# A change to a kernel

A Trainium2 kernel in raw Bass. Each change is traced through the code before it is run; then its result is given, and at the end why.

## The inputs

From the reference program:

~~~python
kernel_name = 'mk_gnn_resnorm_d1_gnn_r8_98109c'
_drawn_inputs = setup_inputs
def setup_inputs(seed: int=0):
    np.random.seed(seed)
    _w = jnp.asarray
    def _rec_inputs():
        import jax
        import jax.numpy as jnp
        _gk = jax.random.key(seed)
        x = -8.776e-05 + 1 * jax.random.normal(jax.random.fold_in(_gk, 1), (12500, 128), jnp.float32)
        src = jax.random.randint(jax.random.fold_in(_gk, 2), (400000,), 0, 12500, jnp.int32)
        dst = jnp.minimum((12500 * jax.random.uniform(jax.random.fold_in(_gk, 3), (400000,)) ** 2.0).astype(jnp.int32), 99999)
        _o = jnp.argsort(dst, stable=True)
        src = src[_o]
        dst = dst[_o]
        edge_weight = jax.random.uniform(jax.random.fold_in(_gk, 12), (400000,), jnp.float32, 0.0, 12)
        return (x, src, dst, edge_weight)
    x, src, dst, edge_weight = _rec_inputs()
    def _L0_gnn_setup():
        import jax, jax.numpy as jnp
        import numpy as np
        import math
        N_ATOMS = 5000
        HIDDEN = 128
        NUM_RBF = 50
        CUTOFF = 10.0
        N_EDGES = 80000
        key = jax.random.key(seed)
        ks = jax.random.split(key, 12)
        s = lambda fan_in: 1.0 / np.sqrt(fan_in)
        inp = {'h': jax.random.normal(ks[0], (N_ATOMS, HIDDEN), dtype=jnp.float32), 'edge_index': jax.random.randint(ks[1], (2, N_EDGES), 0, N_ATOMS, dtype=jnp.int64), 'distances': jax.random.uniform(ks[2], (N_EDGES,), dtype=jnp.float32) * 12.0, 'fw1': jax.random.uniform(ks[3], (NUM_RBF, HIDDEN), jnp.float32, -s(NUM_RBF), s(NUM_RBF)), 'fb1': jnp.zeros((HIDDEN,), jnp.float32), 'fw2': jax.random.uniform(ks[4], (HIDDEN, HIDDEN), jnp.float32, -s(HIDDEN), s(HIDDEN)), 'fb2': jnp.zeros((HIDDEN,), jnp.float32), 'pw': jax.random.uniform(ks[5], (HIDDEN, HIDDEN), jnp.float32, -s(HIDDEN), s(HIDDEN)), 'pb': jnp.zeros((HIDDEN,), jnp.float32), 'mw1': jax.random.uniform(ks[6], (HIDDEN, HIDDEN), jnp.float32, -s(HIDDEN), s(HIDDEN)), 'mb1': jnp.zeros((HIDDEN,), jnp.float32), 'mw2': jax.random.uniform(ks[7], (HIDDEN, HIDDEN), jnp.float32, -s(HIDDEN), s(HIDDEN)), 'mb2': jnp.zeros((HIDDEN,), jnp.float32)}
        return inp
    _L0_gnn_all = _L0_gnn_setup()
    _L0_gnn_in = {k: v for k, v in _L0_gnn_all.items() if k in ('fw1', 'fb1', 'fw2', 'fb2', 'pw', 'pb', 'mw1', 'mb1', 'mw2', 'mb2')}
    del _L0_gnn_all
    return {'x': x, 'src': src, 'dst': dst, 'edge_weight': edge_weight, 'L0_gnn_fw1': _L0_gnn_in['fw1'], 'L0_gnn_fb1': _L0_gnn_in['fb1'], 'L0_gnn_fw2': _L0_gnn_in['fw2'], 'L0_gnn_fb2': _L0_gnn_in['fb2'], 'L0_gnn_pw': _L0_gnn_in['pw'], 'L0_gnn_pb': _L0_gnn_in['pb'], 'L0_gnn_mw1': _L0_gnn_in['mw1'], 'L0_gnn_mb1': _L0_gnn_in['mb1'], 'L0_gnn_mw2': _L0_gnn_in['mw2'], 'L0_gnn_mb2': _L0_gnn_in['mb2']}
def setup_inputs(seed=0):
    import zlib
    import numpy as np
    out = dict(_drawn_inputs(seed))
    spreads = {'L0_gnn_fb1': (0.0, 0.8),
     'L0_gnn_fb2': (0.0, 0.346),
     'L0_gnn_pb': (0.0, 0.432),
     'L0_gnn_mb1': (0.0, 0.512),
     'L0_gnn_mb2': (0.0, 0.1)}
    factors = {'edge_weight': 4.688, 'L0_gnn_fw1': 8.0, 'L0_gnn_fw2': 7.36, 'L0_gnn_pw': 3.245}
    for name, (base, spread) in spreads.items():
        noise = np.random.default_rng([zlib.crc32(name.encode()), seed]).standard_normal(out[name].shape)
        drawn = base * np.exp(spread * noise) if base else spread * noise
        out[name] = jnp.asarray(drawn.astype(out[name].dtype))
    for name, factor in factors.items():
        out[name] = (out[name] * factor).astype(out[name].dtype)
    return out
~~~

## The kernel

This version passes the check below. Parts that the changes do not touch are left out, as marked.

~~~python
import math
from contextlib import ExitStack
import concourse.bass as bass
from concourse import mybir
F32, I32, BF16 = mybir.dt.float32, mybir.dt.int32, mybir.dt.bfloat16
ALU, ACT, AX = mybir.AluOpType, mybir.ActivationFunctionType, mybir.AxisListType
NODES, HIDDEN, EDGES = 12500, 128, 400000
RBF, CUTOFF, EPS = 50, 10.0, 1e-5
WIDTH = CUTOFF / RBF * 0.5
P = 128
EDGE_COLS = 625
ROWS = EDGES // EDGE_COLS
GROUPS = ROWS // P
BLOCKS = -(-EDGE_COLS // P)
ROW_SLOTS = BLOCKS * P
# ... lines 16 to 20 left out
MACRO = 4
WINDOW = 192
WINDOW1 = 64
ORDER = (0, 2, 1, 3)
UNIT = 4 * MACRO
MACROS = P // MACRO
UNITS = P // UNIT
# ... lines 28 to 30 left out
EXTRA_TILES = ROWS * (BLOCKS - 1)
EXTRA_GROUPS = EXTRA_TILES // P
ALL_TILES = ROWS * BLOCKS
ALL_GROUPS = ALL_TILES // P
NODE_TILE = 125
# ... lines 36 to 41 stand in the diff
    ctx = ExitStack()
    with ctx:
        def sb(name, shape, dtype=F32):
            return ctx.enter_context(nc.sbuf_tensor(name, shape, dtype))
        def sem(name):
            return ctx.enter_context(nc.semaphore(name))
        proj = nc.dram_tensor("proj_rows", (NODES, HIDDEN), F32).ap()
        dist_tiles = nc.dram_tensor("dist_tiles", (ALL_TILES + 1, P), F32).ap()
        ids_tiles = nc.dram_tensor("ids_tiles", (ALL_TILES + 1, P), I32).ap()
        extra_dist = nc.dram_tensor("extra_dist", (EXTRA_TILES, P), F32).ap()
# ... lines 52 to 59 left out
        before = sb("before", [P, P])
        all_ones = sb("all_ones", [P, P])
        iota_i = sb("iota_i", [P, ROW_SLOTS], I32)
        iota_f = sb("iota_f", [P, ROW_SLOTS])
# ... lines 64 to 86 left out
        ones_cols = sb("ones_cols", [P, EDGE_COLS])
        counts = sb("counts", [P, GROUPS])
        row_dist = sb("row_dist", [P, P])
        row_ids = sb("row_ids", [P, P], I32)
# ... lines 91 to 100 left out
        src_next = sb("src_next", [P, P], I32)
        dst_next = sb("dst_next", [P, P])
        cut_next = sb("cut_next", [P, P])
        src_now = sb("src_now", [P, P], I32)
        dst_now = sb("dst_now", [P, P])
        cut_now = sb("cut_now", [P, P])
        farthest = sb("farthest", [P, 2])
# ... lines 108 to 111 left out
        act_t = sb("act_t", [P, 2, 512])
        gathered = sb("gathered", [P, 2 * UNIT, P])
        message = sb("message", [P, 2, 512])
        member = sb("member", [P, 2, MACRO, WINDOW])
# ... lines 116 to 129 stand in the diff
        beyond = sb("beyond", [P, 2])
        dst_left = sb("dst_left", [P, MACRO])
        x_ring = sb("x_ring", [NODE_TILE, RING, 512])
# ... lines 133 to 145 left out
        ps_misc = bank("ps_misc")
# ... lines 147 to 149 left out
        const_built = sem("const_built")
        pool_step = sem("pool_step")
        dve_step = sem("dve_step")
# ... lines 153 to 165 left out
        empty_stored = sem("empty_stored")
        class Pass:
            def __init__(self, name):
# ... lines 169 to 183 left out
                self.added = sem(name + "_added")
        main = Pass("main")
        extra = Pass("extra")
        general = Pass("general")
        extra_flagged = sem("extra_flagged")
        extra_counted = sem("extra_counted")
        n_extra_ready = sem("n_extra_ready")
        chosen_ready = sem("chosen_ready")
        chosen_used = sem("chosen_used")
        list_ready = sem("list_ready")
        extra_step = sem("extra_step")
        extra_rows_loaded = sem("extra_rows_loaded")
        extra_dist_stored = sem("extra_dist_stored")
# ... lines 197 to 205 stand in the diff
        agg_done = sem("agg_done")
        node_step = sem("node_step")
        node_h = sem("node_h")
# ... lines 209 to 214 left out
        x_again = [sem(f"x_again{i}") for i in range(RING)]
        out_stored = [sem(f"out_stored{i}") for i in range(RING)]
        paused = sem("paused")
        def wait_apart(engine, semaphore, value):
            engine.wait_ge(semaphore, value)
            engine.sem_inc(paused, 1)
        block = ctx.enter_context(nc.Block())
        @block.sync
        def _(sp):
            def load_edges(g):
                if not isinstance(g, int) or g > 0:
                    sp.wait_ge(main.rows_ready, g)
                sp.dma_start(dist[:, 0:EDGE_COLS], edge_rows[0][bass.ds(g * P, P), :]).then_inc(edges_loaded, 16)
                sp.dma_start(src_in[:, :], edge_rows[1][bass.ds(g * P, P), :]).then_inc(edges_loaded, 16)
                sp.dma_start(dst_in[:, :], edge_rows[2][bass.ds(g * P, P), :]).then_inc(edges_loaded, 16)
            def store_rows(g):
                sp.wait_ge(compacted, g + 1)
# ... lines 232 to 238 stand in the diff
            sp.dma_start(fw2_sb[:, :], fw2).then_inc(weights_loaded, 16)
            sp.dma_start(mw2_sb[:, :], mw2).then_inc(weights_loaded, 16)
            for i, b in enumerate((fb2, pb, mb2, mb1)):
# ... lines 242 to 248 left out
            for part in range(3):
                sp.dma_start(bias_lanes[part:part + 1, :, :], bias_parts[0:1, part, :, :]).then_inc(bias_placed, 16)
            def load_x(i, sems, slot):
                sp.dma_start(x_ring[:, slot, :].rearrange("p (j f) -> p j f", f=P),
                             x_nodes[:, bass.ds(i * CHUNK, CHUNK), :]).then_inc(sems[slot], 16)
# ... lines 254 to 264 left out
            for slot in range(RING):
                sp.wait_ge(proj_stored[slot], 16 * len(range(slot, CHUNKS, RING)))
            sp.sem_inc(proj_table, 1)
            def load_unit(tiles, stride_rows, unit, parity, loaded):
                rows = tiles[bass.ds(unit * (UNIT * stride_rows), UNIT * stride_rows), :]
                for half in range(2):
                    v = rows.rearrange("(k h b) s -> h b k s", h=2, b=stride_rows)[half, 0]
# ... lines 272 to 277 stand in the diff
                for q in range(UNITS):
                    unit = g * UNITS + q
                    if not (isinstance(unit, int) and unit < 2):
                        sp.wait_ge(main.squared, unit)
# ... lines 282 to 284 left out
                if next_edges:
                    load_edges(g + 2)
            group(0, False, True)
# ... lines 288 to 316 stand in the diff
                    sp.dma_start(row_ids[:, :], ids_tiles[bass.ds(k * P, P), :]).then_inc(general_rows_loaded, 16)
# ... lines 318 to 331 stand in the diff
                  .then_inc(out_stored[i % RING], 16)
            for slot in range(RING):
                sp.wait_ge(out_stored[slot], 16 * len(range(slot, CHUNKS, RING)))
        @block.gpsimd
        def _(pool):
            n = [0]
            def step(ins):
                n[0] += 1
                ins.then_inc(pool_step, 1)
                pool.wait_ge(pool_step, n[0])
            step(nc.gpsimd.memset(fw1_halves[:, :, :], 0.0))
            pool.sem_inc(fw1_cleared, 1)
# ... lines 344 to 365 left out
            pool.sem_inc(const_built, 1)
            pool.wait_ge(proj_table, 1)
            def gather_tile(table, c, slot, done):
                nc.gpsimd.indirect_dma_start(
                    out=gathered[:, slot, :], out_offset=None, in_=proj,
                    in_offset=bass.IndirectOffsetOnAxis(ap=table[:, c:c + 1], axis=0)).then_inc(done, 16)
            def gather_unit(p, unit, parity, first):
                pool.wait_ge(p.index_ready, unit + 1)
                for j in range(MACRO):
                    if not first:
                        wait_apart(pool, p.msg_ready, unit * MACRO + (j - 7))
                    for t in range(MACRO):
                        c = MACRO * j + ORDER[t]
                        gather_tile(index[:, parity, :], c, UNIT * parity + MACRO * j + t,
# ... lines 380 to 413 stand in the diff
                        wait_apart(pool, general_slots_free, k * UNITS + (q + 1))
                        for j in range(MACRO):
                            for t in range(MACRO):
                                gather_tile(src_now, UNIT * q + MACRO * j + ORDER[t], MACRO * j + t,
                                            general.gathered[j])
            for i in range(CHUNKS):
# ... lines 420 to 426 left out
                pool.sem_inc(node_scaled, 1)
        @block.scalar
        def _(act):
# ... lines 430 to 455 left out
            def silu(p, macro, parity):
                act.wait_ge(p.h_ready, macro + 1)
                nc.scalar.activation(act_t[:, parity, :], ps_h[parity][:, :], ACT.Silu).then_inc(p.act_ready, 1)
# ... lines 459 to 464 left out
            radial(main, 0, 0)
            with act.Fori(0, GROUPS * UNITS - 2, 2) as u:
                pair(u, False)
# ... lines 468 to 480 stand in the diff
                with act.Fori(0, ALL_GROUPS * UNITS) as u:
                    act.wait_ge(general.dist_loaded[0], 32 * (u + 1))
                    radial(general, u, 0, wait=False)
# ... lines 484 to 499 left out
        def _(pe):
# ... lines 501 to 528 left out
            def turn_rows(p, k):
                pe.wait_ge(p.rows_ready, k + 1)
                for c, t in enumerate((row_src, row_dst, row_cut)):
                    nc.tensor.transpose(ps_rows[:, c * P:(c + 1) * P], t[:, :], ident[:, :])
                nc.tensor.transpose(ps_rows[0:1, 3 * P:4 * P], row_min[:, :], ident[:, :]).then_inc(p.turned, 1)
            def spread_base(p, k, windows):
                pe.wait_ge(p.base_ready, k + 1)
                nc.tensor.matmul(ps_misc[:, 0:windows], ones_row[0:1, :], base_f[0:1, 0:windows],
                                 start=True, stop=True).then_inc(p.base_spread, 1)
            def first_layer(p, n, units):
                pe.wait_ge(p.rbf_ready, units)
                for half in range(2):
                    last = nc.tensor.matmul(ps_h[n % 2][:, 256 * half:256 * half + 256], fw1_halves[:, half, :],
                                            rbf[:, (n // MACRO) % 2, n % MACRO, :], start=True, stop=True)
                last.then_inc(p.h_ready, 1)
            def second_layer(p, macro, n):
# ... lines 545 to 547 left out
                for t in range(MACRO):
                    last = nc.tensor.matmul(ps_w[n % 2][:, t * P:(t + 1) * P], act_t[:, n % 2, t * P:(t + 1) * P],
                                            fw2_sb[:, :], start=False, stop=True, skip_group_check=True)
                last.then_inc(p.w_ready, 1)
            def sum_shared(p, macro, n, bank_wait):
                pe.wait_ge(p.msg_ready, macro + 1)
                if bank_wait is not None:
                    pe.wait_ge(p.added, bank_wait + 1)
                for t in range(MACRO):
# ... lines 557 to 562 stand in the diff
                for n in range(MACROS):
                    if n + 1 < MACROS or not last:
                        first_layer(main, n + 1, unit + ((n + 1) // MACRO + 1))
                    second_layer(main, at + n, n)
                    if n >= 1:
                        sum_shared(main, at + (n - 1), n - 1, at if n == 1 else at + (n - 2) if n >= 3 else None)
                    if n == 28 and not last:
# ... lines 570 to 575 stand in the diff
            spread_base(main, 0, MACROS)
            first_layer(main, 0, 1)
            with pe.Fori(0, GROUPS - 1) as g:
                group(g, False)
            group(GROUPS - 1, True)
            def sum_single(p, macro, n, bank_wait):
                pe.wait_ge(p.msg_ready, macro + 1)
                pe.wait_ge(p.added, bank_wait + 1)
                for t in range(MACRO):
                    last = nc.tensor.matmul(ps_sum[n % 2][:, WINDOW1 * t:WINDOW1 * (t + 1)],
# ... lines 586 to 623 stand in the diff
                with pe.Fori(0, ALL_GROUPS) as k:
                    turn_rows(general, k)
                    for q in range(UNITS):
                        for j in range(MACRO):
# ... lines 628 to 630 left out
                            wait_apart(pe, general.msg_ready, macro + 1)
                            with pe.Fori(0, ALL_WINDOWS) as w:
                                pe.wait_ge(wide_members, macro * ALL_WINDOWS + w + 1)
                                for t in range(MACRO):
                                    last = nc.tensor.matmul(
# ... lines 636 to 665 left out
        def _(dve):
            at = {"n": 0, "base": 0, "sem": dve_step}
            def step(ins):
                at["n"] += 1
                ins.then_inc(at["sem"], 1)
            def settle():
                dve.wait_ge(at["sem"], at["base"] + at["n"])
            def done(ins):
                step(ins)
                settle()
# ... lines 676 to 753 left out
            def tables_cosine():
                done(V.tensor_scalar(row_a[:, :], row_b[:, :], COS[8], None, ALU.mult))
                for c in range(7, 0, -1):
                    done(V.scalar_tensor_tensor(out=row_a[:, :], in0=row_a[:, :], scalar=COS[c], in1=row_b[:, :],
                                                op0=ALU.add, op1=ALU.mult))
                done(V.tensor_scalar(row_a[:, :], row_a[:, :], 1.0, None, ALU.add))
                done(V.tensor_tensor(row_a[:, :], row_a[:, :], row_a[:, :], ALU.mult))
            def tables_rows(p, row_d):
                step(V.scalar_tensor_tensor(out=row_cut[:, :], in0=row_d, scalar=CUTOFF, in1=row_a[:, :],
                                            op0=ALU.is_le, op1=ALU.mult))
                done(V.tensor_scalar(row_b[:, :], row_d, CUTOFF, NO_NODE, ALU.is_gt, ALU.mult))
                done(V.tensor_tensor(row_b[:, :], row_b[:, :], row_dst[:, :], ALU.add))
                done(V.tensor_reduce(row_min[:, :], row_b[:, :], op=ALU.min, axis=AX.X))
                dve.sem_inc(p.rows_ready, 1)
            def tables_turned(p, k):
                dve.wait_ge(p.turned, k + 1)
                step(V.tensor_copy(src_next[:, :], ps_rows[:, 0:P]))
                step(V.tensor_copy(cut_next[:, :], ps_rows[:, 2 * P:3 * P]))
                done(V.tensor_copy(dst_next[:, :], ps_rows[:, P:2 * P]))
# ... lines 773 to 783 left out
            def tables_window(p, k, windows, which):
# ... lines 785 to 792 left out
                dve.sem_inc(p.tables_ready, 1)
            def tables(p, k, row_d, row_i, windows, window, which):
# ... lines 795 to 799 left out
                tables_turned(p, k)
                tables_window(p, k, windows, which)
            def give_index(p, table, q, parity):
                step(V.tensor_copy(index[:, parity, :], table[:, UNIT * q:UNIT * (q + 1)]))
                settle()
                dve.sem_inc(p.index_ready, 1)
            def take_tables(windows):
                step(V.tensor_copy(src_now[:, :], src_next[:, :]))
                step(V.tensor_copy(dst_now[:, :], dst_next[:, :]))
                step(V.tensor_copy(cut_now[:, :], cut_next[:, :]))
                if windows:
                    step(V.tensor_copy(base_now[0:1, 0:windows], base_next[0:1, 0:windows]))
                settle()
            def members(n, window):
                for t in range(MACRO):
                    c = MACRO * n + ORDER[t]
                    V.tensor_scalar(member[:, n % 2, t, 0:window], iota_f[:, 0:window], dst_now[:, c:c + 1],
                                    cut_now[:, c:c + 1], ALU.is_equal, ALU.mult)
            def messages(p, macro, n, gathers):
                dve.wait_ge(p.w_ready, macro + 1)
                dve.wait_ge(p.gathered[n % 8], gathers)
                g0 = MACRO * (n % 8)
                V.tensor_tensor(message[:, n % 2, :], ps_w[n % 2][:, :],
                                gathered[:, g0:g0 + MACRO, :].rearrange("p t f -> p (t f)"), ALU.mult)\
                 .then_inc(p.msg_ready, 1)
# ... lines 825 to 831 left out
            def next_group(g, n):
# ... lines 833 to 845 left out
                elif n == 29:
                    tables_turned(main, g)
                    give_index(main, src_next, 0, 0)
# ... lines 849 to 861 stand in the diff
                    if n + 1 < MACROS:
                        members(n + 1, WINDOW)
                    start = shared_start(n)
# ... lines 865 to 878 left out
            dve.wait_ge(const_built, 2)
            before_groups, per_group = at["n"], DVE_GROUP_STEPS
            with dve.Fori(0, GROUPS - 1) as g:
                at["n"], at["base"] = 0, g * per_group + before_groups
                group(g, False)
# ... lines 884 to 917 stand in the diff
                    start = dve.value_load(base_now[0:1, c:c + 1], min_val=0, max_val=AGG_COLS - WINDOW1)
                    if t == 0:
                        dve.wait_ge(p.summed, macro + 1)
# ... lines 921 to 955 stand in the diff
                done(V.memset(agg[:, :], 0.0))
                with dve.Fori(0, ALL_GROUPS) as k:
                    at["n"], at["base"] = 0, k * DVE_GENERAL_STEPS + (settled + 1)
                    dve.wait_ge(general_rows_loaded, 32 * (k + 1))
                    tables_angle(row_dist[:, :], row_ids[:, :])
                    tables_cosine()
                    tables_rows(general, row_dist[:, :])
                    tables_turned(general, k)
                    dve.sem_inc(general.tables_ready, 1)
                    take_tables(0)
                    dve.sem_inc(general.index_ready, 1)
                    for q in range(UNITS):
                        for j in range(MACRO):
# ... lines 969 to 972 left out
                            dve.sem_inc(paused, 1)
# ... lines 974 to 993 left out
            at["sem"], at["n"], at["base"] = node_step, 0, 0
# ... lines 995 to 1012 left out
DVE_EXTRA_STEPS = 40
DVE_GENERAL_STEPS = 62
# ... lines 1015 to 1031 left out
~~~

## The check

Each version is built for the chip and then run in the instruction-level simulator with its race detector on. The run must end, and the outputs must be finite and agree with the reference within bounds. A version can fail by a data race, a semaphore race, a deadlock, NaN or inf, wrong values, a read of memory that it has not written, or a refusal by the build. The simulator fills memory that was never written with NaN and refuses most reads of bytes that still belong to an earlier tile.

## Change 1, to the kernel above

~~~diff
--- before.py
+++ after.py
@@ -36,6 +36,9 @@
 CHUNK = 4
 CHUNK_NODES = NODE_TILE * CHUNK
 CHUNKS = NODES // CHUNK_NODES
+N_CHOICES = GROUPS * (BLOCKS - 1)
+CHOSEN = 8
+CHOICES = [range(c, min(c + CHOSEN, N_CHOICES)) for c in range(0, N_CHOICES, CHOSEN)]
 RING = 4
 COS = [(-1) ** k / math.factorial(2 * k) for k in range(9)]
 def build(nc, x, src, dst, edge_weight, fw1, fb1, fw2, fb2, pw, pb, mw1, mb1, mw2, mb2, out):
@@ -116,14 +119,14 @@
         index = sb("index", [P, 2, UNIT], I32)
         agg = sb("agg", [P, AGG_COLS])
         more = sb("more", [P, GROUPS, BLOCKS - 1])
-        rank = sb("rank", [P, GROUPS * (BLOCKS - 1)])
+        rank = sb("rank", [P, N_CHOICES])
         tile_id = sb("tile_id", [P, GROUPS, BLOCKS - 1])
         tile_id_i = sb("tile_id_i", [P, GROUPS, BLOCKS - 1], I32)
         total = sb("total", [P, 1])
         offset = sb("offset", [P, 1])
         n_extra_i = sb("n_extra_i", [P, 1], I32)
         outside_i = sb("outside_i", [P, 1], I32)
-        chosen = sb("chosen", [P, 2, P])
+        chosen = sb("chosen", [P, CHOSEN, P])
         extra_list = sb("extra_list", [P, 1], I32)
         empty_dist = sb("empty_dist", [1, P])
         empty_ids = sb("empty_ids", [1, P], I32)
@@ -197,9 +200,10 @@
         beyond_flagged = sem("beyond_flagged")
         beyond_counted = sem("beyond_counted")
         outside_ready = sem("outside_ready")
-        extra_rows_free = sem("extra_rows_free")
+        extra_over = sem("extra_over")
         general_slots_free = sem("general_slots_free")
         general_step = sem("general_step")
+        outside_step = sem("outside_step")
         general_rows_loaded = sem("general_rows_loaded")
         wide_members = sem("wide_members")
         wide_moved = sem("wide_moved")
@@ -232,7 +236,6 @@
                 sp.dma_start(dist_rows[bass.ds(g * P, P), :], dist[:, :]).then_inc(rows_stored, 16)
                 sp.dma_start(ids_rows[bass.ds(g * P, P), :], ids[:, :]).then_inc(rows_stored, 16)
                 sp.wait_ge(rows_stored, 32 * (g + 1))
-            sp.sem_inc(extra_rows_free, 1)
             load_edges(0)
             sp.dma_start(pw_sb[:, :], pw).then_inc(weights_loaded, 16)
             sp.dma_start(mw1_sb[:, :], mw1).then_inc(weights_loaded, 16)
@@ -272,6 +275,9 @@
                     sp.dma_start(dist_bc[64 * half:64 * half + 64, parity, :, :]
                                  .rearrange("p m (t s) -> p (m t) s", s=P),
                                  v.partition_broadcast(64)).then_inc(loaded[parity], 16)
+            sp.wait_ge(const_built, 2)
+            sp.dma_start(dist_tiles[ALL_TILES:ALL_TILES + 1, :], empty_dist[:, :]).then_inc(empty_stored, 16)
+            sp.dma_start(ids_tiles[ALL_TILES:ALL_TILES + 1, :], empty_ids[:, :]).then_inc(empty_stored, 16)
             store_rows(0)
             load_edges(1)
             def group(g, last, next_edges):
@@ -288,29 +294,37 @@
             with sp.Fori(1, GROUPS - 2) as g:
                 group(g, False, True)
             group(GROUPS - 2, False, False)
+            for i in range(RING):
+                load_x(i, x_again, i)
             group(GROUPS - 1, True, False)
-            sp.wait_ge(const_built, 2)
-            sp.dma_start(dist_tiles[ALL_TILES:ALL_TILES + 1, :], empty_dist[:, :]).then_inc(empty_stored, 16)
-            sp.dma_start(ids_tiles[ALL_TILES:ALL_TILES + 1, :], empty_ids[:, :]).then_inc(empty_stored, 16)
-            sp.wait_ge(empty_stored, 32)
-            sp.wait_ge(main.squared, GROUPS * UNITS + 1)
+            def store_extra(k):
+                sp.wait_ge(extra_rows_loaded, 32 * (k + 1))
+                sp.dma_start(extra_dist[bass.ds(k * P, P), :], row_dist[:, :]).then_inc(extra_dist_stored, 16)
+                sp.wait_ge(extra_dist_stored, 16 * (k + 1))
+            def extra_units(k, q):
+                with sp.If(n_extra > k * P + q * UNIT):
+                    if q >= 2:
+                        sp.wait_ge(extra.squared, k * UNITS + q)
+                    elif isinstance(k, int):
+                        sp.wait_ge(main.squared, GROUPS * UNITS + q)
+                    load_unit(extra_dist, 1, k * UNITS + q, q % 2, extra.dist_loaded)
+                    if q + 1 < UNITS:
+                        extra_units(k, q + 1)
+            store_extra(0)
             sp.wait_ge(n_extra_ready, 1)
             n_extra = sp.value_load(n_extra_i[0:1, 0:1], min_val=0, max_val=EXTRA_TILES)
-            with sp.Fori(0, EXTRA_GROUPS) as k:
-                with sp.If(n_extra > k * P):
-                    sp.wait_ge(extra_rows_loaded, 32 * (k + 1))
-                    sp.dma_start(extra_dist[bass.ds(k * P, P), :], row_dist[:, :]).then_inc(extra_dist_stored, 16)
-                    sp.wait_ge(extra_dist_stored, 16 * (k + 1))
-                    sp.sem_inc(extra_rows_free, 1)
-                    wait_apart(sp, extra.squared, k * UNITS + 1)
-                    for q in range(UNITS):
-                        with sp.If(n_extra > k * P + q * UNIT):
-                            if q >= 2:
-                                sp.wait_ge(extra.squared, k * UNITS + q)
-                            load_unit(extra_dist, 1, k * UNITS + q, q % 2, extra.dist_loaded)
+            extra_units(0, 0)
+            with sp.If(n_extra > P):
+                with sp.Fori(1, EXTRA_GROUPS) as k:
+                    with sp.If(n_extra > k * P):
+                        store_extra(k)
+                        wait_apart(sp, extra.squared, k * UNITS + 1)
+                        extra_units(k, 0)
+                sp.wait_ge(outside_ready, 2)
             sp.wait_ge(outside_ready, 1)
             outside = sp.value_load(outside_i[0:1, 0:1], min_val=0, max_val=2 * P)
             with sp.If(outside > 0):
+                sp.wait_ge(extra_over, 1)
                 with sp.Fori(0, ALL_GROUPS) as k:
                     sp.wait_ge(general.tables_ready, k + 1)
                     sp.dma_start(row_dist[:, :], dist_tiles[bass.ds(k * P, P), :]).then_inc(general_rows_loaded, 16)
@@ -318,14 +332,10 @@
                     for q in range(UNITS):
                         sp.wait_ge(general.squared, k * UNITS + (q + 1))
                         load_unit(dist_tiles, 1, k * UNITS + q, 0, general.dist_loaded)
-            def load_x_again(i, slot):
-                load_x(i, x_again, slot)
-            for i in range(RING):
-                load_x_again(i, i)
             for i in range(CHUNKS):
                 if i >= 1 and i - 1 + RING < CHUNKS:
                     sp.wait_ge(node_summed, i)
-                    load_x_again(i - 1 + RING, (i - 1) % RING)
+                    load_x(i - 1 + RING, x_again, (i - 1) % RING)
                 sp.wait_ge(node_normed, i + 1)
                 sp.dma_start(out_nodes[:, i * CHUNK:(i + 1) * CHUNK, :],
                              y_ring[:, i % RING, :].rearrange("p (j f) -> p j f", f=P))\
@@ -380,34 +390,52 @@
                                     p.gathered[MACRO * parity + j])
             for parity in range(2):
                 gather_unit(main, parity, parity, True)
-            with pool.Fori(2, GROUPS * UNITS, 2) as u:
+            ahead = (GROUPS - 1) * UNITS + UNITS // 2
+            with pool.Fori(2, ahead, 2) as u:
                 for parity in range(2):
                     gather_unit(main, u + parity, parity, False)
+            def gather_rows():
+                for rows, tiles in ((row_dist, dist_tiles), (row_ids, ids_tiles)):
+                    nc.gpsimd.indirect_dma_start(
+                        out=rows[:, :], out_offset=None, in_=tiles,
+                        in_offset=bass.IndirectOffsetOnAxis(ap=extra_list[:, 0:1], axis=0),
+                    ).then_inc(extra_rows_loaded, 16)
             pool.wait_ge(empty_stored, 32)
             pool.wait_ge(rows_stored, 32 * GROUPS)
+            pool.wait_ge(list_ready, 1)
+            gather_rows()
+            with pool.Fori(ahead, GROUPS * UNITS, 2) as u:
+                for parity in range(2):
+                    gather_unit(main, u + parity, parity, False)
+            def extra_units(k, q):
+                with pool.If(n_extra > k * P + q * UNIT):
+                    for j in range(MACRO):
+                        if q >= 2:
+                            wait_apart(pool, extra.msg_ready, k * MACROS + (MACRO * q + j - 7))
+                        elif isinstance(k, int):
+                            pool.wait_ge(main.msg_ready, GROUPS * MACROS + MACRO * q + j - 7)
+                        for t in range(MACRO):
+                            gather_tile(src_now, UNIT * q + MACRO * j + ORDER[t],
+                                        UNIT * (q % 2) + MACRO * j + t, extra.gathered[MACRO * (q % 2) + j])
+                    if q + 1 < UNITS:
+                        extra_units(k, q + 1)
             pool.wait_ge(n_extra_ready, 1)
             n_extra = pool.value_load(n_extra_i[0:1, 0:1], min_val=0, max_val=EXTRA_TILES)
-            with pool.Fori(0, EXTRA_GROUPS) as k:
-                with pool.If(n_extra > k * P):
-                    pool.wait_ge(list_ready, k + 1)
-                    wait_apart(pool, extra_rows_free, k + 1)
-                    for rows, tiles in ((row_dist, dist_tiles), (row_ids, ids_tiles)):
-                        nc.gpsimd.indirect_dma_start(
-                            out=rows[:, :], out_offset=None, in_=tiles,
-                            in_offset=bass.IndirectOffsetOnAxis(ap=extra_list[:, 0:1], axis=0),
-                        ).then_inc(extra_rows_loaded, 16)
-                    wait_apart(pool, extra.index_ready, k + 1)
-                    for q in range(UNITS):
-                        with pool.If(n_extra > k * P + q * UNIT):
-                            for j in range(MACRO):
-                                if q >= 2:
-                                    wait_apart(pool, extra.msg_ready, k * MACROS + (MACRO * q + j - 7))
-                                for t in range(MACRO):
-                                    gather_tile(src_now, UNIT * q + MACRO * j + ORDER[t],
-                                                UNIT * (q % 2) + MACRO * j + t, extra.gathered[MACRO * (q % 2) + j])
+            pool.wait_ge(extra.index_ready, 1)
+            extra_units(0, 0)
+            with pool.If(n_extra > P):
+                with pool.Fori(1, EXTRA_GROUPS) as k:
+                    with pool.If(n_extra > k * P):
+                        pool.wait_ge(list_ready, k + 1)
+                        wait_apart(pool, extra_dist_stored, 16 * k)
+                        gather_rows()
+                        wait_apart(pool, extra.index_ready, k + 1)
+                        extra_units(k, 0)
+                pool.wait_ge(outside_ready, 2)
             pool.wait_ge(outside_ready, 1)
             outside = pool.value_load(outside_i[0:1, 0:1], min_val=0, max_val=2 * P)
             with pool.If(outside > 0):
+                pool.wait_ge(extra_over, 1)
                 with pool.Fori(0, ALL_GROUPS) as k:
                     pool.wait_ge(general.index_ready, k + 1)
                     for q in range(UNITS):
@@ -468,13 +496,18 @@
             pair(GROUPS * UNITS - 2, True)
             act.wait_ge(n_extra_ready, 1)
             n_extra = act.value_load(n_extra_i[0:1, 0:1], min_val=0, max_val=EXTRA_TILES)
-            with act.Fori(0, EXTRA_GROUPS) as k:
-                with act.If(n_extra > k * P):
-                    for q in range(UNITS):
-                        with act.If(n_extra > k * P + q * UNIT):
-                            radial(extra, k * UNITS + q, q % 2)
-                            for j in range(MACRO):
-                                silu(extra, k * MACROS + (MACRO * q + j), j % 2)
+            def extra_units(k, q):
+                with act.If(n_extra > k * P + q * UNIT):
+                    radial(extra, k * UNITS + q, q % 2)
+                    for j in range(MACRO):
+                        silu(extra, k * MACROS + (MACRO * q + j), j % 2)
+                    if q + 1 < UNITS:
+                        extra_units(k, q + 1)
+            extra_units(0, 0)
+            with act.If(n_extra > P):
+                with act.Fori(1, EXTRA_GROUPS) as k:
+                    extra_units(k, 0)
+                act.wait_ge(outside_ready, 2)
             act.wait_ge(outside_ready, 1)
             outside = act.value_load(outside_i[0:1, 0:1], min_val=0, max_val=2 * P)
             with act.If(outside > 0):
@@ -557,6 +590,32 @@
                     last = nc.tensor.matmul(ps_sum[n % 2][:, 0:WINDOW], message[:, n % 2, t * P:(t + 1) * P],
                                             member[:, n % 2, t, :], start=(t == 0), stop=(t == MACRO - 1))
                 last.then_inc(p.summed, 1)
+            def count_extra():
+                pe.wait_ge(extra_flagged, 1)
+                nc.tensor.matmul(ps_misc[:, 0:1], before[:, :], total[:, :], start=True, stop=True)
+                nc.tensor.matmul(ps_misc[:, 1:2], all_ones[:, :], total[:, :], start=True, stop=True)\
+                  .then_inc(extra_counted, 1)
+            def choose(k, part):
+                ids_flat = tile_id[:, :, :].rearrange("p g b -> p (g b)")
+                for c in CHOICES[part]:
+                    pe.wait_ge(chosen_ready, k * N_CHOICES + (c + 1))
+                    nc.tensor.matmul(ps_misc[:, 0:1], chosen[:, c % CHOSEN, :], ids_flat[:, c:c + 1],
+                                     start=(c == 0), stop=(c == N_CHOICES - 1)).then_inc(chosen_used, 1)
+            def count_beyond(times):
+                pe.wait_ge(beyond_flagged, times)
+                nc.tensor.matmul(ps_misc[:, 0:1], all_ones[:, :], beyond[:, 0:1], start=True, stop=True)\
+                  .then_inc(beyond_counted, 1)
+            def prepare_extra(n):
+                if n == 2:
+                    count_extra()
+                elif n in (6, 9, 12):
+                    choose(0, (n - 6) // 3)
+                elif n == 23:
+                    turn_rows(extra, 0)
+                elif n == 26:
+                    spread_base(extra, 0, P)
+                elif n == 30:
+                    count_beyond(1)
             def group(g, last):
                 at = g * MACROS
                 unit = g * UNITS
@@ -570,6 +629,8 @@
                         turn_rows(main, g + 1)
                     if n == 30 and not last:
                         spread_base(main, g + 1, MACROS)
+                    if last:
+                        prepare_extra(n)
                 sum_shared(main, at + (MACROS - 1), MACROS - 1, at + (MACROS - 2))
             pe.wait_ge(const_built, 2)
             turn_rows(main, 0)
@@ -586,38 +647,36 @@
                                             message[:, n % 2, t * P:(t + 1) * P], member[:, n % 2, t, 0:WINDOW1],
                                             start=True, stop=True)
                 last.then_inc(p.summed, 1)
-            pe.wait_ge(extra_flagged, 1)
-            nc.tensor.matmul(ps_misc[:, 0:1], before[:, :], total[:, :], start=True, stop=True)
-            nc.tensor.matmul(ps_misc[:, 1:2], all_ones[:, :], total[:, :], start=True, stop=True)\
-              .then_inc(extra_counted, 1)
+            def extra_units(k, q):
+                with pe.If(n_extra > k * P + q * UNIT):
+                    at, unit = k * MACROS, k * UNITS + q
+                    m = MACRO * q
+                    first_layer(extra, m, unit + 1)
+                    for j in range(MACRO):
+                        if j + 1 < MACRO:
+                            first_layer(extra, m + j + 1, unit + 1)
+                        second_layer(extra, at + (m + j), m + j)
+                        if j >= 1:
+                            if isinstance(k, int) and q == 0 and j == 1:
+                                pe.wait_ge(main.added, GROUPS * MACROS + 1)
+                            sum_single(extra, at + (m + j - 1), m + j - 1,
+                                       MACRO * (at + (m + max(j - 2, 0))))
+                    sum_single(extra, at + (m + MACRO - 1), m + MACRO - 1, MACRO * (at + (m + MACRO - 2)))
+                    if q + 1 < UNITS:
+                        extra_units(k, q + 1)
             pe.wait_ge(n_extra_ready, 1)
             n_extra = pe.value_load(n_extra_i[0:1, 0:1], min_val=0, max_val=EXTRA_TILES)
-            with pe.Fori(0, EXTRA_GROUPS) as k:
-                with pe.If(n_extra > k * P):
-                    choices = GROUPS * (BLOCKS - 1)
-                    ids_flat = tile_id[:, :, :].rearrange("p g b -> p (g b)")
-                    for c in range(choices):
-                        pe.wait_ge(chosen_ready, k * choices + (c + 1))
-                        nc.tensor.matmul(ps_misc[:, 0:1], chosen[:, c % 2, :], ids_flat[:, c:c + 1],
-                                         start=(c == 0), stop=(c == choices - 1)).then_inc(chosen_used, 1)
-                    turn_rows(extra, k)
-                    spread_base(extra, k, P)
-                    for q in range(UNITS):
-                        with pe.If(n_extra > k * P + q * UNIT):
-                            at, unit = k * MACROS, k * UNITS + q
-                            m = MACRO * q
-                            first_layer(extra, m, unit + 1)
-                            for j in range(MACRO):
-                                if j + 1 < MACRO:
-                                    first_layer(extra, m + j + 1, unit + 1)
-                                second_layer(extra, at + (m + j), m + j)
-                                if j >= 1:
-                                    sum_single(extra, at + (m + j - 1), m + j - 1,
-                                               MACRO * (at + (m + max(j - 2, 0))))
-                            sum_single(extra, at + (m + MACRO - 1), m + MACRO - 1, MACRO * (at + (m + MACRO - 2)))
-            pe.wait_ge(beyond_flagged, 1)
-            nc.tensor.matmul(ps_misc[:, 0:1], all_ones[:, :], beyond[:, 0:1], start=True, stop=True)\
-              .then_inc(beyond_counted, 1)
+            extra_units(0, 0)
+            with pe.If(n_extra > P):
+                with pe.Fori(1, EXTRA_GROUPS) as k:
+                    with pe.If(n_extra > k * P):
+                        for part in range(len(CHOICES)):
+                            choose(k, part)
+                        turn_rows(extra, k)
+                        spread_base(extra, k, P)
+                        extra_units(k, 0)
+                count_beyond(2)
+                pe.wait_ge(outside_ready, 2)
             pe.wait_ge(outside_ready, 1)
             outside = pe.value_load(outside_i[0:1, 0:1], min_val=0, max_val=2 * P)
             with pe.If(outside > 0):
@@ -849,13 +908,80 @@
                     tables_base(main, MACROS, WINDOW)
                 elif n == 31:
                     tables_window(main, g, MACROS, 0)
+            def number_extra(part):
+                flat = more[:, :, :].rearrange("p g b -> p (g b)")
+                if part == 0:
+                    for b in range(BLOCKS - 1):
+                        step(V.tensor_scalar(more[:, :, b], counts[:, :], float(P * (b + 1)), None, ALU.is_gt))
+                    done(V.tensor_copy(tile_id[:, :, :], tile_id_i[:, :, :]))
+                    step(V.tensor_scalar(tile_id[:, :, :], tile_id[:, :, :], -float(ALL_TILES), None, ALU.add))
+                    done(V.tensor_tensor_scan(rank[:, :], ones_cols[:, 0:N_CHOICES], flat, 0.0, ALU.mult, ALU.add))
+                    done(V.tensor_copy(total[:, :], rank[:, N_CHOICES - 1:N_CHOICES]))
+                    dve.sem_inc(extra_flagged, 1)
+                if part == 1:
+                    done(V.tensor_tensor(rank[:, :], rank[:, :], flat, ALU.subtract))
+                    dve.wait_ge(extra_counted, 1)
+                    step(V.tensor_copy(n_extra_i[:, :], ps_misc[:, 1:2]))
+                    done(V.tensor_copy(offset[:, :], ps_misc[:, 0:1]))
+                    done(V.tensor_scalar(rank[:, :], rank[:, :], offset[:, 0:1], None, ALU.add))
+                    dve.sem_inc(n_extra_ready, 1)
+            def choose(k, part):
+                flat = more[:, :, :].rearrange("p g b -> p (g b)")
+                for c in CHOICES[part]:
+                    if c >= CHOSEN:
+                        dve.wait_ge(chosen_used, k * N_CHOICES + (c - CHOSEN + 1))
+                    V.tensor_scalar(chosen[:, c % CHOSEN, :], iota_f[:, 0:P], rank[:, c:c + 1], flat[:, c:c + 1],
+                                    ALU.is_equal, ALU.mult).then_inc(chosen_ready, 1)
+            def write_list(k):
+                dve.wait_ge(chosen_used, k * N_CHOICES + N_CHOICES)
+                step(V.tensor_scalar(extra_list[:, :], ps_misc[:, 0:1], float(ALL_TILES), None, ALU.add))
+                done(V.tensor_scalar(rank[:, :], rank[:, :], -float(P), None, ALU.add))
+                dve.sem_inc(list_ready, 1)
+            def flag_beyond():
+                step(V.tensor_scalar(beyond[:, 0:1], farthest[:, 0:1], float(WINDOW), None, ALU.is_ge))
+                done(V.tensor_scalar(beyond[:, 1:2], farthest[:, 1:2], float(WINDOW1), None, ALU.is_ge))
+                done(V.tensor_tensor(beyond[:, 0:1], beyond[:, 0:1], beyond[:, 1:2], ALU.add))
+                dve.sem_inc(beyond_flagged, 1)
+            def take_outside(times):
+                dve.wait_ge(beyond_counted, times)
+                done(V.tensor_copy(outside_i[:, :], ps_misc[:, 0:1]))
+                dve.sem_inc(outside_ready, 1)
+            def prepare_extra(n):
+                if n == 0:
+                    number_extra(0)
+                elif n == 3:
+                    number_extra(1)
+                elif n in (4, 7, 10):
+                    choose(0, (n - 4) // 3)
+                elif n == 13:
+                    write_list(0)
+                elif n == 19:
+                    dve.wait_ge(extra_rows_loaded, 32)
+                    tables_angle(row_dist[:, :], row_ids[:, :])
+                elif n == 20:
+                    tables_cosine()
+                elif n == 21:
+                    tables_rows(extra, row_dist[:, :])
+                elif n == 24:
+                    tables_turned(extra, 0)
+                    done(V.tensor_copy(src_now[:, :], src_next[:, :]))
+                    dve.sem_inc(extra.index_ready, 1)
+                    tables_base(extra, P, WINDOW1)
+                elif n == 27:
+                    tables_window(extra, 0, P, 1)
+                elif n == 28:
+                    flag_beyond()
+                elif n == 31:
+                    take_outside(1)
             def group(g, last):
                 first = g * MACROS
                 take_tables(MACROS)
                 members(0, WINDOW)
                 for n in range(MACROS):
                     messages(main, first + n, n, g * (64 * MACROS // 8) + 64 * (n // 8 + 1))
-                    if not last:
+                    if last:
+                        prepare_extra(n)
+                    else:
                         next_group(g + 1, n)
                     if n >= 1:
                         add_shared(main, first + (n - 1), n - 1, start)
@@ -884,34 +1010,6 @@
                 assert at["n"] == per_group, at["n"]
             at["n"], at["base"] = before_groups + (GROUPS - 1) * per_group, 0
             group(GROUPS - 1, True)
-            def number_extra():
-                for b in range(BLOCKS - 1):
-                    step(V.tensor_scalar(more[:, :, b], counts[:, :], float(P * (b + 1)), None, ALU.is_gt))
-                done(V.tensor_copy(tile_id[:, :, :], tile_id_i[:, :, :]))
-                choices = GROUPS * (BLOCKS - 1)
-                flat = more[:, :, :].rearrange("p g b -> p (g b)")
-                step(V.tensor_scalar(tile_id[:, :, :], tile_id[:, :, :], -float(ALL_TILES), None, ALU.add))
-                done(V.tensor_tensor_scan(rank[:, :], ones_cols[:, 0:choices], flat, 0.0, ALU.mult, ALU.add))
-                done(V.tensor_copy(total[:, :], rank[:, choices - 1:choices]))
-                dve.sem_inc(extra_flagged, 1)
-                done(V.tensor_tensor(rank[:, :], rank[:, :], flat, ALU.subtract))
-                dve.wait_ge(extra_counted, 1)
-                step(V.tensor_copy(n_extra_i[:, :], ps_misc[:, 1:2]))
-                done(V.tensor_copy(offset[:, :], ps_misc[:, 0:1]))
-                done(V.tensor_scalar(rank[:, :], rank[:, :], offset[:, 0:1], None, ALU.add))
-                dve.sem_inc(n_extra_ready, 1)
-            def list_extra(k):
-                choices = GROUPS * (BLOCKS - 1)
-                flat = more[:, :, :].rearrange("p g b -> p (g b)")
-                for c in range(choices):
-                    if c >= 2:
-                        dve.wait_ge(chosen_used, k * choices + (c - 1))
-                    V.tensor_scalar(chosen[:, c % 2, :], iota_f[:, 0:P], rank[:, c:c + 1], flat[:, c:c + 1],
-                                    ALU.is_equal, ALU.mult).then_inc(chosen_ready, 1)
-                dve.wait_ge(chosen_used, k * choices + choices)
-                step(V.tensor_scalar(extra_list[:, :], ps_misc[:, 0:1], float(ALL_TILES), None, ALU.add))
-                done(V.tensor_scalar(rank[:, :], rank[:, :], -float(P), None, ALU.add))
-                dve.sem_inc(list_ready, 1)
             def add_single(p, macro, n):
                 for t in range(MACRO):
                     c = MACRO * n + ORDER[t]
@@ -921,35 +1019,39 @@
                     dve.wait_ge(p.added, macro * MACRO + (t + 1))
                     V.tensor_tensor(agg[:, bass.ds(start, WINDOW1)], agg[:, bass.ds(start, WINDOW1)],
                                     ps_sum[n % 2][:, WINDOW1 * t:WINDOW1 * (t + 1)], ALU.add).then_inc(p.added, 1)
-            number_extra()
+            def extra_units(k, q):
+                with dve.If(n_extra > k * P + q * UNIT):
+                    m, first = MACRO * q, k * MACROS
+                    for n in range(m, m + MACRO):
+                        members(n, WINDOW1)
+                        messages(extra, first + n, n, k * (64 * MACROS // 8) + 64 * (n // 8 + 1))
+                        if n > m:
+                            add_single(extra, first + (n - 1), n - 1)
+                    add_single(extra, first + (m + MACRO - 1), m + MACRO - 1)
+                    if q + 1 < UNITS:
+                        extra_units(k, q + 1)
             dve.wait_ge(main.added, GROUPS * MACROS + 1)
+            take_tables(P)
             n_extra = dve.value_load(n_extra_i[0:1, 0:1], min_val=0, max_val=EXTRA_TILES)
-            with dve.Fori(0, EXTRA_GROUPS) as k:
-                with dve.If(n_extra > k * P):
-                    at["sem"], at["n"], at["base"] = extra_step, 0, k * DVE_EXTRA_STEPS
-                    list_extra(k)
-                    dve.wait_ge(extra_rows_loaded, 32 * (k + 1))
-                    tables(extra, k, row_dist[:, :], row_ids[:, :], P, WINDOW1, 1)
-                    take_tables(P)
-                    assert at["n"] == DVE_EXTRA_STEPS, at["n"]
-                    dve.sem_inc(extra.index_ready, 1)
-                    for q in range(UNITS):
-                        with dve.If(n_extra > k * P + q * UNIT):
-                            m, first = MACRO * q, k * MACROS
-                            for n in range(m, m + MACRO):
-                                members(n, WINDOW1)
-                                messages(extra, first + n, n, k * (64 * MACROS // 8) + 64 * (n // 8 + 1))
-                                if n > m:
-                                    add_single(extra, first + (n - 1), n - 1)
-                            add_single(extra, first + (m + MACRO - 1), m + MACRO - 1)
+            extra_units(0, 0)
+            with dve.If(n_extra > P):
+                with dve.Fori(1, EXTRA_GROUPS) as k:
+                    with dve.If(n_extra > k * P):
+                        at["sem"], at["n"], at["base"] = extra_step, 0, (k - 1) * DVE_EXTRA_STEPS
+                        for part in range(len(CHOICES)):
+                            choose(k, part)
+                        write_list(k)
+                        dve.wait_ge(extra_rows_loaded, 32 * (k + 1))
+                        tables(extra, k, row_dist[:, :], row_ids[:, :], P, WINDOW1, 1)
+                        take_tables(P)
+                        assert at["n"] == DVE_EXTRA_STEPS, at["n"]
+                        dve.sem_inc(extra.index_ready, 1)
+                        extra_units(k, 0)
+                at["sem"], at["n"], at["base"] = outside_step, 0, 0
+                flag_beyond()
+                take_outside(2)
+            dve.sem_inc(extra_over, 1)
             at["sem"], at["n"], at["base"] = general_step, 0, 0
-            step(V.tensor_scalar(beyond[:, 0:1], farthest[:, 0:1], float(WINDOW), None, ALU.is_ge))
-            done(V.tensor_scalar(beyond[:, 1:2], farthest[:, 1:2], float(WINDOW1), None, ALU.is_ge))
-            done(V.tensor_tensor(beyond[:, 0:1], beyond[:, 0:1], beyond[:, 1:2], ALU.add))
-            dve.sem_inc(beyond_flagged, 1)
-            dve.wait_ge(beyond_counted, 1)
-            done(V.tensor_copy(outside_i[:, :], ps_misc[:, 0:1]))
-            dve.sem_inc(outside_ready, 1)
             outside = dve.value_load(outside_i[0:1, 0:1], min_val=0, max_val=2 * P)
             settled = at["n"]
             with dve.If(outside > 0):
~~~

### Trace

1. Diff in order.
- Constants `N_CHOICES`, `CHOSEN = 8`, `CHOICES`. `chosen` grows from 2 to 8 slots, 3 KiB more per partition; `rank` is renamed in size only.
- Semaphores: `extra_rows_free` goes; `extra_over` and `outside_step` come.
- sp: empty tiles are stored early, `load_x` into `x_again` slots precedes the last group, extra group 0 is peeled, its loads nest through `extra_units`.
- pool: the main loop splits at `ahead`, `gather_rows` sits between, extra group 0 is peeled with waits on `main.msg_ready`.
- act: nested extra units.
- pe: `prepare_extra(n)` in the last group uses `ps_misc` and `ps_rows`; group 0 is peeled, and `count_beyond(2)` is conditional.
- dve: `prepare_extra(n)` writes `more`, `rank`, `chosen`, `extra_list`, row tables, `src_next`, `src_now`; then `take_tables(P)` and peeled group 0.

2. Sizes. ROWS = 400000/625 = 640, GROUPS = 5, BLOCKS = 5, so N_CHOICES = 20 and CHOICES has parts of 8, 8 and 4. DVE runs parts at n = 4, 7, 10; PE at n = 6, 9, 12. Both tests map to parts 0, 1, 2.

3. Does the `chosen` ring deadlock? At DVE n = 7, c = 8 waits `chosen_used` 1 and c = 15 waits 8, all given by PE at n = 6. PE n = 6 needs `chosen_ready` 8, given at DVE n = 4. Part 2 waits 9 to 12, given at PE n = 9. `write_list` at n = 13 waits 20, given at PE n = 12. DVE `messages` at n needs PE's `second_layer` of n, which PE reaches after its n-1 hook, so each wait is met.

4. The other hooks. `extra_flagged` at DVE 0, PE 2, `extra_counted` read at DVE 3. `rows_ready` at DVE 21, PE turns at 23, DVE reads at 24. The base is handed from DVE 24 to PE 26, read at 27. `beyond_flagged` at 28, PE 30, `take_outside` 31. Producer precedes consumer in each.

5. `ps_misc` reuse. The accumulation in column 0 runs over PE n = 6, 9, 12 with no other printed `ps_misc` matmul between, since `spread_base(main, ...)` needs `not last`. DVE reads of the count settle through `done` before `chosen_ready`; the list read settles before `base_ready`; `beyond_flagged` follows the extra window's place. The bank's writes are ordered by these.

6. Pool against DVE. `ahead` = 4*8 + 4 = 36, so units through 35 (macros 0 to 15 of the last group) are gathered before `list_ready`. DVE reaches n = 13 with those. After it `gather_rows` issues, then units 36 to 39. DVE n = 19 needs the rows and macro 19, both issued later without a need of n = 19. No cycle. `row_dist` is stored by sp after `extra_rows_loaded` 32; for k = 1 the pool waits `extra_dist_stored` 16.

7. Slots at the hand-over. Extra unit 0, macro j waits `main.msg_ready` 160 + j - 7 = 153 + j, which is the message of last-group n = 24 + j, the last user of `gathered` slots 4j. Unit 1, j = 3 waits 160, n = 31. Slot reuse holds. On sp, `main.squared` 40 + q continues the main pattern of waiting `unit`. On PE `main.added` 161 precedes the first `sum_single`, so `ps_sum` is free.

8. DVE step counts. Group 0 stays on `dve_step`; the loop uses base (k-1)*40, so k = 1 starts `extra_step` at 0. The flag steps after that loop use `outside_step`. For the general path n = 0, memset makes 1, base is `settled + 1` = 1. Consistent. `outside_i` is rewritten only if n_extra > 128, where each reader on another engine waits `outside_ready` 2. The number of kept edges per row averages 625*10/56.3, about 111, so a few dozen rows should exceed 128: n_extra is likely above 16 and below 128.

9. Who touches `src_now`? At n = 24: `done(V.tensor_copy(src_now[:, :], src_next[:, :]))` then `dve.sem_inc(extra.index_ready, 1)`. The last group's own units take their indices into `index` by `give_index`; whether unit 7's copy from `src_now` is before n = 24 lies in left-out lines, so that stays undecided.

10. Pool then runs `pool.wait_ge(extra.index_ready, 1)` and `gather_tile(src_now, ...)`, indirect DMAs whose offsets are read from `src_now[:, c:c+1]`. Unit 0 may issue from message 153 on, unit 1 from 157 to 160. Does DVE write `src_now` again? After the last group it runs `dve.wait_ge(main.added, GROUPS * MACROS + 1)` and `take_tables(P)`, whose first line is `step(V.tensor_copy(src_now[:, :], src_next[:, :]))`, unchanged. That is a second write of the full table.

11. Is that write ordered after pool's reads? DVE's waits since n = 24 are `main.gathered` (pool issues those DMAs before the extra gathers), `w_ready`, `summed`, the base and beyond counts, and its own `main.added` and `dve_step`. The first DVE wait on `extra.gathered` is in `messages(extra, ...)`, after `take_tables`. Pool waits for nothing from after `take_tables` in units 0 and 1. So offset reads of up to 32 gathers and the DVE write of the same SBUF bytes are unordered. Equal values do not order them. Pool begins these gathers while DVE is in its tail, so the overlap is real.

12. The second take also writes `dst_now`, `cut_now` and `base_now`; their printed readers are DVE instructions or DVE value loads, in that engine's stream. Only `src_now` has a foreign reader.

13. Early `load_x` into `x_ring`: sp has waited all `proj_stored` before, so the projection's use is over. `empty_dist` is stored after `const_built` 2. No fault appears.

14. Weighing: the handshakes at steps 3 to 8 close. Step 11 stays open on every schedule in which n_extra > 0, and no wait closes it. The undecided copy in step 9 would give wrong values, but rests on unseen lines. The forecast is a data race on `src_now` between pool's extra gathers and DVE's `take_tables(P)`.

Verdict before the run: it fails with a data race (chance of passing: 17 in 100).

### Result

The version failed with a data race.

~~~text
RaceCondition: Single-core race (core 0)
WRITE(src_now) without proper synchronization with prior op READ(src_now) that updates extra_gathered0 to 16, but this WRITE only waited on extra_gathered0 >= 0.
Prior Instruction I-1399 :  PL DMACopy out=[dt.float32@gathered_set:[[4096, 128], [1, 128]]] in=[dt.float32@proj_rows_set:[[128, 12500], [1, 128]], dt.int32@src_now_set:[[128, 128], [1, 1]], R[Pool_last_index_1397]] queue=qPoolDynamic mode=Copy oob_is_err=True cce_op=AluOpType.bypass single_packet=False ant_dge_precooked=False  update:S[extra_gathered0]+=16
Current Instruction I-10338 : DVE TensorCopy wait:S[main_added]>=161 out=[dt.int32@src_now_set:[[128, 128], [1, 128]]] in=[dt.int32@src_next_set:[[128, 128], [1, 128]]]  update:S[dve_step]++1
~~~

## Trying a fix

Step 11 found this. I-1399 is the pool's slot 0 gather reading `src_now`, posting `extra_gathered0` to 16; I-10338 is the first copy of DVE's `take_tables(P)`, behind `main_added` 161. The table is already in place from n = 24, so the second copy should go.

~~~diff
--- before.py
+++ after.py
@@ -1032,5 +1032,8 @@
                         extra_units(k, q + 1)
             dve.wait_ge(main.added, GROUPS * MACROS + 1)
-            take_tables(P)
+            step(V.tensor_copy(dst_now[:, :], dst_next[:, :]))
+            step(V.tensor_copy(cut_now[:, :], cut_next[:, :]))
+            step(V.tensor_copy(base_now[0:1, 0:P], base_next[0:1, 0:P]))
+            settle()
             n_extra = dve.value_load(n_extra_i[0:1, 0:1], min_val=0, max_val=EXTRA_TILES)
             extra_units(0, 0)
~~~

The next write of `src_now` then comes in a later extra group or in the general path, after the DVE messages have waited for every extra gather issued. One fewer step is counted by `at["n"]` on `dve_step`, and no printed assert counts this tail. The three kept tables have only DVE readers in print. Likely left is a fault hidden by this one, such as the last index copy around n = 24 in left-out lines. Chance of passing: 80 in 100.

The patched version passed the check.

The run confirms that the reported race is gone and that no other was hidden behind it in the simulated run; the patched version was not run on a chip. The patch cures the fault: the second write of `src_now` is removed and no wait is added. It gives up no overlap and no part of the change. The last index copy around n = 24 was a guess at left-out lines, and the pass reports no fault there.

## Why change 1 failed

The rule that decides the case comes from the message: a write that comes after another queue's read of the same bytes needs a wait, direct or through a chain, that covers that read's completion. Before the change, `take_tables(P)` stood before the `extra.index_ready` increment, and that order protected the same copy.

On a chip the write would store the bytes already there, because no printed line changes `src_next` between the two copies. Harm is therefore unlikely, though not run.

The trace in hindsight. The forecast of the trace was right. Steps 10 and 11 decided it and hold. The counts hold when recounted: 153 + j to 160 for the message waits, 16 + 16 = 32 gathers, `main.added` 161, `ahead` 36. Step 9 rests on left-out lines and stays undecided there; the patched version keeps the copy at 24 and passes, so the simulator found no wrong values from it. Step 8's figure for `n_extra` is an estimate, and the race needs only `n_extra` above 0. The result fits the closures in steps 3 to 8, since the patched version keeps those handshakes. Step 12's other tables, which the patched version still copies at the same place, raised no report.

To carry over. When a table copy and its ready signal are moved earlier, look for a remaining later copy into the same buffer, and check that it waits for the readers the signal has released, even if it writes equal values.
